# A change to a kernel

A Trainium2 kernel in raw Bass. Each change is traced through the code before it is run; then its result is given, and at the end why.

## The inputs

From the reference program:

~~~python
kernel_name = 'mk_cond_resid_d2_seqx_r2_c74ad0'
~~~

The reference program's inputs, by name, type and shape:

~~~text
x: float32 [16, 512, 512]
itok_B_0_8: int32 [16]
itok_B_0_7: int32 [16]
L0_cond_W1: float32 [10, 512, 128]
L0_cond_b1: float32 [10, 128]
L0_cond_W2: float32 [10, 128, 512]
L0_cond_b2: float32 [10, 512]
L0_cond_gamma: float32 [10, 512]
L0_cond_beta: float32 [10, 512]
L1_cond_W1: float32 [512, 2048]
L1_cond_b1: float32 [2048]
L1_cond_W2: float32 [2048, 384]
L1_cond_b2: float32 [384]
L1_cond_We: float32 [8, 2048, 128]
L1_cond_be: float32 [8, 128]
~~~

## The kernel

This version passes the check below.

~~~python
import numpy as np
import concourse.bass as bass
from concourse import mybir
P = 128
class Batch:
    def __init__(self, reg, offset):
        self.reg, self.offset = reg, offset
    def index(self):
        return self.reg + self.offset
    def count(self, per_batch, extra):
        return self.reg * per_batch + (self.offset * per_batch + extra)
def build(nc, xT, x, lang, expert, a_w1, a_b1, a_w2, a_b2, a_gamma, a_beta,
          m_w1, m_b1, m_w2, m_b2, m_we, m_be, out):
    f32, f32r, i32 = mybir.dt.float32, mybir.dt.float32r, mybir.dt.int32
    ALU, ACT = mybir.AluOpType, mybir.ActivationFunctionType
    EPS = 1e-5
    BATCHES, TOK, D = x.shape
    HID = m_b1.shape[0] * m_b1.shape[1]
    SHARED, PART = m_w2.shape[1], m_we.shape[-1]
    LANGS, EXPERTS = a_w1.shape[0], m_we.shape[0]
    KC = D // P
    TT = TOK // P
    HC = HID // P
    LAG = 2
    PAIRS = HC // 2
    def sb(name, shape, dt=f32):
        return nc.alloc_sbuf_tensor(name, shape, dt)
    w1_hi, w1_lo = (sb(f"w1_{h}", [P, HC, KC, P], f32r) for h in ("hi", "lo"))
    w2_hi, w2_lo = (sb(f"w2_{h}", [P, HC, D], f32r) for h in ("hi", "lo"))
    x1T_hi, x1T_lo = (sb(f"x1T_{h}", [P, KC, TOK], f32r) for h in ("hi", "lo"))
    g_raw = sb("g_raw", [P, 2, TOK])
    g_hi, g_lo = (sb(f"g_{h}", [P, 2, TOK], f32r) for h in ("hi", "lo"))
    x1 = sb("x1", [P, TT, D])
    resid = sb("resid", [P, TT, D])
    expert_raw = sb("expert_raw", [P, 2, 2, PART])
    m_bias = sb("m_bias", [P, D])
    m_b1_sb = sb("m_b1_sb", [P, HC])
    xT_raw = sb("xT_raw", [P, 2, TOK])
    xT_hi, xT_lo = (sb(f"xT_{h}", [P, 2, TOK], f32r) for h in ("hi", "lo"))
    x_sb = sb("x_sb", [P, TT, D])
    u = sb("u", [P, 2, D])
    a_w_raw = sb("a_w_raw", [P, 2, D])
    aw1_hi, aw1_lo = (sb(f"aw1_{h}", [P, KC, P], f32r) for h in ("hi", "lo"))
    aw2_hi, aw2_lo = (sb(f"aw2_{h}", [P, D], f32r) for h in ("hi", "lo"))
    h0_raw = xT_raw[:, 0, :]
    h0_hi, h0_lo = (sb(f"h0_{h}", [P, TOK], f32r) for h in ("hi", "lo"))
    b2_bc, gamma_bc, beta_bc = (sb(n, [P, D]) for n in ("b2_bc", "gamma_bc", "beta_bc"))
    a_b1_sb = sb("a_b1_sb", [P, 1])
    stats = sb("stats", [P, 6])
    mean_var = sb("mean_var", [P, 2, 2])
    var_eps = sb("var_eps", [P, 2])
    rstd = sb("rstd", [P, 2])
    spare = sb("spare", [P, 1])
    ones = sb("ones", [P, 1, 1])
    minus_half = sb("minus_half", [P, 1])
    ident = sb("ident", [P, P])
    w_raw = resid
    up = [nc.alloc_psum_tensor(f"up{n}", [P, TOK], f32) for n in range(2)]
    down = [nc.alloc_psum_tensor(f"down{t}", [P, D], f32) for t in range(TT)]
    aux = [nc.alloc_psum_tensor(f"aux{n}", [P, TOK], f32) for n in range(2)]
    def sem(name):
        return nc.alloc_semaphore(name)
    in_xT = [sem(f"in_xT{n}") for n in range(2)]
    in_x = [sem(f"in_x{t}") for t in range(TT)]
    in_aw = [sem(f"in_aw{n}") for n in range(2)]
    in_vec, in_b1, in_mb, in_const = sem("in_vec"), sem("in_b1"), sem("in_mb"), sem("in_const")
    in_e = [sem(f"in_e{n}") for n in range(2)]
    in_w = [sem(f"in_w{n}") for n in range(4)]
    out_done = [sem(f"out_done{t}") for t in range(TT)]
    pe_up, pe_down, pe_y = sem("pe_up"), sem("pe_down"), sem("pe_y")
    pe_a1, pe_a2, pe_tr = sem("pe_a1"), sem("pe_a2"), sem("pe_tr")
    act_g, act_ghi, act_xhi = sem("act_g"), sem("act_ghi"), sem("act_xhi")
    act_h0, act_h0hi, act_x1hi = sem("act_h0"), sem("act_h0hi"), sem("act_x1hi")
    dve_glo, dve_xlo, dve_h0lo, dve_x1lo = sem("dve_glo"), sem("dve_xlo"), sem("dve_h0lo"), sem("dve_x1lo")
    dve_u, dve_st, dve_mv, dve_var, dve_nrm, dve_out = (
        sem(n) for n in ("dve_u", "dve_st", "dve_mv", "dve_var", "dve_nrm", "dve_out"))
    pool_c, pool_ident, pool_aw, pool_awh = sem("pool_c"), sem("pool_ident"), sem("pool_aw"), sem("pool_awh")
    pool_xb, pool_rstd, pool_gm, pool_x1, pool_res = (
        sem(n) for n in ("pool_xb", "pool_rstd", "pool_gm", "pool_x1", "pool_res"))
    pool_eh, pool_e = sem("pool_eh"), sem("pool_e")
    act_whi, dve_w = sem("act_whi"), sem("dve_w")
    def raw(ap):
        return ap.bitcast(f32)
    def three_passes(eng, bank, a_hi, a_lo, b_hi, b_lo, first, last):
        eng.matmul(bank, a_hi, b_hi, start=first, stop=False)
        eng.matmul(bank, a_hi, b_lo, start=False, stop=False)
        return eng.matmul(bank, a_lo, b_hi, start=False, stop=last)
    def pe_up_step(eng, i, j):
        if j >= 2:
            eng.wait_ge(act_g, i.count(HC, j - 1))
        eng.wait_ge(dve_w, 2 * j + 1)
        for k in range(KC):
            if j == 0:
                eng.wait_ge(dve_x1lo, i.count(KC, k + 1))
            last = three_passes(eng, up[j % 2][:, :], w1_hi[:, j, k, :], w1_lo[:, j, k, :],
                                x1T_hi[:, k, :], x1T_lo[:, k, :], k == 0, k == KC - 1)
        last.then_inc(pe_up, 1)
    def pe_down_step(eng, i, j):
        if j == 0:
            eng.wait_ge(dve_out, i.count(TT, 0))
        eng.wait_ge(dve_w, 2 * j + 2)
        if j % 2 == 0:
            eng.wait_ge(pool_e, i.count(PAIRS, j // 2 + 1))
        eng.wait_ge(dve_glo, i.count(HC, j + 1))
        for t in range(TT):
            s = slice(t * P, (t + 1) * P)
            last = three_passes(eng, down[t][:, :], g_hi[:, j % 2, s], g_lo[:, j % 2, s],
                                w2_hi[:, j, :], w2_lo[:, j, :], j == 0, j == HC - 1)
            if j == HC - 1:
                last.then_inc(pe_y, 1)
            elif t == TT - 1:
                last.then_inc(pe_down, 1)
    def pe_adapter_up(eng, m, k):
        if k == 0:
            eng.wait_ge(pool_aw, m.count(2, 1))
        eng.wait_ge(dve_xlo, m.count(KC, k + 1))
        three_passes(eng, aux[0][:, :], aw1_hi[:, k, :], aw1_lo[:, k, :], xT_hi[:, k % 2, :],
                     xT_lo[:, k % 2, :], k == 0, k == KC - 1).then_inc(pe_a1, 1)
    def pe_adapter_down(eng, m, t):
        if t == 0:
            eng.wait_ge(pool_aw, m.count(2, 2))
            eng.wait_ge(dve_h0lo, m.count(1, 1))
        if t >= 2:
            eng.wait_ge(dve_u, m.count(TT, t - 1))
        s = slice(t * P, (t + 1) * P)
        three_passes(eng, aux[(t + 1) % 2][:, :], h0_hi[:, s], h0_lo[:, s],
                     aw2_hi[:, :], aw2_lo[:, :], True, True).then_inc(pe_a2, 1)
    def pe_transpose(eng, m, c):
        if c == 0:
            eng.wait_ge(pool_x1, m.count(TT, TT))
        if c >= 2:
            eng.wait_ge(dve_x1lo, m.count(KC, c - 1))
        for t in range(TT):
            last = eng.transpose(aux[(c + 1) % 2][:, t * P:(t + 1) * P],
                                 x1[:, t, c * P:(c + 1) * P], ident[:, :])
        last.then_inc(pe_tr, 1)
    def act_gelu(eng, i, j):
        eng.wait_ge(pe_up, i.count(HC, j + 1))
        eng.wait_ge(dve_glo, i.count(HC, max(j - 1, 0)))
        eng.activation(g_raw[:, j % 2, :], up[j % 2][:, :], ACT.Gelu,
                       bias=m_b1_sb[:, j:j + 1]).then_inc(act_g, 1)
    def act_gelu_hi(eng, i, j):
        eng.wait_ge(act_g, i.count(HC, j + 1))
        if j >= 2:
            eng.wait_ge(pe_down, i.count(HC - 1, j - 1))
        else:
            eng.wait_ge(pe_y, i.count(TT, 0))
        eng.copy(g_hi[:, j % 2, :], g_raw[:, j % 2, :]).then_inc(act_ghi, 1)
    def weight_tiles(j, n):
        slot = (2 * j + n) % 4
        if n == 0:
            return (w_raw[:, slot, :],
                    *(w[:, j, :, :].rearrange("p k n -> p (k n)") for w in (w1_hi, w1_lo)))
        return (w_raw[:, slot, 0:SHARED], w2_hi[:, j, 0:SHARED], w2_lo[:, j, 0:SHARED])
    def act_weights_hi(eng, j):
        for n in range(2):
            src, hi, _ = weight_tiles(j, n)
            eng.wait_ge(in_w[(2 * j + n) % 4], 16 * ((2 * j + n) // 4 + 1))
            eng.copy(hi, src).then_inc(act_whi, 1)
    def act_xT_hi(eng, m, k):
        eng.wait_ge(in_xT[k % 2], m.count(16 * KC // 2, 16 * (k // 2 + 1)))
        eng.wait_ge(pe_a1, m.count(KC, max(k - 1, 0)))
        eng.copy(xT_hi[:, k % 2, :], xT_raw[:, k % 2, :]).then_inc(act_xhi, 1)
    def act_relu(eng, m):
        eng.wait_ge(pe_a1, m.count(KC, KC))
        eng.wait_ge(dve_xlo, m.count(KC, KC))
        eng.wait_ge(in_b1, m.count(16, 16))
        eng.activation(h0_raw, aux[0][:, :], ACT.Relu, bias=a_b1_sb[:, 0:1]).then_inc(act_h0, 1)
        eng.wait_ge(act_h0, m.count(1, 1))
        eng.wait_ge(pe_a2, m.count(TT, 0))
        eng.copy(h0_hi[:, :], h0_raw).then_inc(act_h0hi, 1)
    def act_x1T_hi(eng, m, c):
        eng.wait_ge(pe_tr, m.count(KC, c + 1))
        eng.wait_ge(pe_up, m.count(HC, 0))
        eng.copy(x1T_hi[:, c, :], aux[(c + 1) % 2][:, :]).then_inc(act_x1hi, 1)
    def dve_gelu_lo(eng, i, j):
        eng.wait_ge(act_ghi, i.count(HC, j + 1))
        eng.tensor_tensor(g_lo[:, j % 2, :], g_raw[:, j % 2, :], raw(g_hi[:, j % 2, :]),
                          ALU.subtract).then_inc(dve_glo, 1)
    def dve_weights_lo(eng, j):
        for n in range(2):
            src, hi, lo = weight_tiles(j, n)
            eng.wait_ge(act_whi, 2 * j + n + 1)
            eng.tensor_tensor(lo, src, raw(hi), ALU.subtract).then_inc(dve_w, 1)
    def dve_xT_lo(eng, m, k):
        eng.wait_ge(act_xhi, m.count(KC, k + 1))
        eng.tensor_tensor(xT_lo[:, k % 2, :], xT_raw[:, k % 2, :], raw(xT_hi[:, k % 2, :]),
                          ALU.subtract).then_inc(dve_xlo, 1)
    def dve_relu_lo(eng, m):
        eng.wait_ge(act_h0hi, m.count(1, 1))
        eng.tensor_tensor(h0_lo[:, :], h0_raw, raw(h0_hi[:, :]), ALU.subtract).then_inc(dve_h0lo, 1)
    def dve_x1T_lo(eng, m, c):
        eng.wait_ge(act_x1hi, m.count(KC, c + 1))
        eng.tensor_tensor(x1T_lo[:, c, :], aux[(c + 1) % 2][:, :], raw(x1T_hi[:, c, :]),
                          ALU.subtract).then_inc(dve_x1lo, 1)
    def dve_moments(eng, m, t):
        s = t % 2
        eng.wait_ge(pe_a2, m.count(TT, t + 1))
        eng.wait_ge(pool_xb, m.count(2 * TT, 2 * t + 1))
        eng.tensor_tensor(u[:, s, :], aux[(t + 1) % 2][:, :], u[:, s, :], ALU.add).then_inc(dve_u, 1)
        eng.wait_ge(dve_u, m.count(TT, t + 1))
        eng.bn_stats(stats[:, :], u[:, s, :]).then_inc(dve_st, 1)
        eng.wait_ge(dve_st, m.count(TT, t + 1))
        eng.memset(spare[:, :], 0.0)
        eng.bn_aggr(mean_var[:, s, :], stats[:, :]).then_inc(dve_mv, 1)
        eng.wait_ge(dve_mv, m.count(TT, t + 1))
        eng.tensor_scalar(var_eps[:, s:s + 1], mean_var[:, s, 1:2], EPS, None, ALU.add).then_inc(dve_var, 1)
    def dve_normalise(eng, m, t):
        s = t % 2
        eng.wait_ge(pool_rstd, m.count(TT, t + 1))
        eng.tensor_scalar(u[:, s, :], u[:, s, :], mean_var[:, s, 0:1], rstd[:, s:s + 1],
                          ALU.subtract, ALU.mult).then_inc(dve_nrm, 1)
    def dve_output(eng, i, t):
        eng.wait_ge(pe_y, i.count(TT, t + 1))
        eng.wait_ge(pool_res, i.count(TT, t + 1))
        eng.tensor_tensor(resid[:, t, :], down[t][:, :], resid[:, t, :], ALU.add).then_inc(dve_out, 1)
    def pool_adapter_weights(eng, m, n):
        hi, lo = ((aw1_hi[:, :, :].rearrange("p k n -> p (k n)"), aw1_lo[:, :, :].rearrange("p k n -> p (k n)"))
                  if n == 0 else (aw2_hi[:, :], aw2_lo[:, :]))
        eng.wait_ge(in_aw[n], m.count(16, 16))
        eng.wait_ge(pe_a1 if n == 0 else pe_a2, m.count(KC if n == 0 else TT, 0))
        eng.tensor_tensor(hi, a_w_raw[:, n, :], ones[:, 0, :].to_broadcast([P, D]), ALU.mult).then_inc(pool_awh, 1)
        eng.wait_ge(pool_awh, m.count(2, n + 1))
        eng.tensor_tensor(lo, a_w_raw[:, n, :], raw(hi), ALU.subtract).then_inc(pool_aw, 1)
    def add_biases(eng, m, t):
        s = t % 2
        eng.wait_ge(in_x[t], m.count(16, 16))
        if t == 0:
            eng.wait_ge(in_vec, m.count(48, 48))
        eng.wait_ge(pool_x1, m.count(TT, max(t - 1, 0)))
        eng.tensor_tensor(u[:, s, :], x_sb[:, t, :], b2_bc[:, :], ALU.add).then_inc(pool_xb, 1)
        eng.wait_ge(pool_xb, m.count(2 * TT, 2 * t + 1))
        eng.tensor_tensor(x_sb[:, t, :], x_sb[:, t, :], beta_bc[:, :], ALU.add).then_inc(pool_xb, 1)
    def pool_rsqrt(eng, m, t):
        s = t % 2
        eng.wait_ge(dve_var, m.count(TT, t + 1))
        eng.wait_ge(dve_nrm, m.count(TT, max(t - 1, 0)))
        eng.tensor_tensor(rstd[:, s:s + 1], var_eps[:, s:s + 1], minus_half[:, :], ALU.pow).then_inc(pool_rstd, 1)
    def pool_finish(eng, m, t, has_last):
        s = t % 2
        eng.wait_ge(dve_nrm, m.count(TT, t + 1))
        eng.tensor_tensor(u[:, s, :], u[:, s, :], gamma_bc[:, :], ALU.mult).then_inc(pool_gm, 1)
        eng.wait_ge(pool_gm, m.count(TT, t + 1))
        eng.wait_ge(pool_xb, m.count(2 * TT, 2 * t + 2))
        if has_last:
            eng.wait_ge(pool_res, m.count(TT, 0))
        eng.wait_ge(pe_tr, m.count(KC, 0))
        eng.tensor_tensor(x1[:, t, :], u[:, s, :], x_sb[:, t, :], ALU.add).then_inc(pool_x1, 1)
    def pool_residual(eng, i, t):
        eng.wait_ge(pool_x1, i.count(TT, TT))
        eng.wait_ge(in_mb, i.count(16, 32))
        eng.wait_ge(out_done[t], i.count(16, 0))
        eng.tensor_tensor(resid[:, t, :], x1[:, t, :], m_bias[:, :], ALU.add).then_inc(pool_res, 1)
    def pool_expert(eng, m, p, has_last):
        js, cols = slice(2 * p, 2 * p + 2), slice(SHARED, D)
        eng.wait_ge(in_e[p % 2], m.count(16 * PAIRS // 2, 16 * (p // 2 + 1)))
        if has_last:
            last = Batch(m.reg, m.offset - 1)
            if p < PAIRS - 1:
                eng.wait_ge(pe_down, last.count(HC - 1, 2 * p + 2))
            else:
                eng.wait_ge(pe_y, last.count(TT, TT))
        eng.tensor_tensor(w2_hi[:, js, cols], expert_raw[:, p % 2, :, :], ones[:, :, :].to_broadcast([P, 2, PART]), ALU.mult).then_inc(pool_eh, 1)
        eng.wait_ge(pool_eh, m.count(PAIRS, p + 1))
        eng.tensor_tensor(w2_lo[:, js, cols], expert_raw[:, p % 2, :, :], raw(w2_hi[:, js, cols]),
                          ALU.subtract).then_inc(pool_e, 1)
    def load_xT(eng, m, k):
        if k < 2:
            eng.wait_ge(dve_xlo, m.count(KC, 0))
            if k == 0:
                eng.wait_ge(dve_h0lo, m.count(1, 0))
        else:
            eng.wait_ge(dve_xlo, m.count(KC, k - 1))
        eng.dma_start(xT_raw[:, k % 2, :], xT[m.index(), k, :, :]).then_inc(in_xT[k % 2], 16)
    def load_adapter(eng, m, language):
        eng.wait_ge(pool_aw, m.count(2, 0))
        eng.dma_start(a_w_raw[:, 0, :], a_w1[language, :, :]).then_inc(in_aw[0], 16)
        eng.dma_start(a_w_raw[:, 1, :], a_w2[language, :, :]).then_inc(in_aw[1], 16)
        eng.wait_ge(act_h0, m.count(1, 0))
        eng.dma_start(a_b1_sb[:, :], a_b1[language, :, :]).then_inc(in_b1, 16)
        eng.wait_ge(pool_x1, m.count(TT, 0))
        for dst, src in ((b2_bc, a_b2), (gamma_bc, a_gamma), (beta_bc, a_beta)):
            eng.dma_start(dst[:, :], src[language, :, :].to_broadcast([P, D])).then_inc(in_vec, 16)
    def load_x(eng, m):
        eng.wait_ge(pool_x1, m.count(TT, 0))
        for t in range(TT):
            eng.dma_start(x_sb[:, t, :], x[m.index(), t * P:(t + 1) * P, :]).then_inc(in_x[t], 16)
    def load_weights(eng, chunks):
        for j in chunks:
            for n in range(2):
                v = 2 * j + n
                if v >= 4:
                    eng.wait_ge(dve_w, v - 3)
                src = m_w1[j, :, :] if n == 0 else m_w2[j * P:(j + 1) * P, :]
                eng.dma_start(w_raw[:, v % 4, 0:src.shape[-1]], src).then_inc(in_w[v % 4], 16)
    def load_expert(eng, m, expert_id, p):
        eng.wait_ge(pool_e, m.count(PAIRS, max(p - 1, 0)))
        eng.dma_start(expert_raw[:, p % 2, :, :], m_we[expert_id, p, :, :, :]).then_inc(in_e[p % 2], 16)
    def load_expert_bias(eng, m, expert_id):
        eng.wait_ge(pool_res, m.count(TT, 0))
        eng.dma_start(m_bias[:, SHARED:D], m_be[expert_id, :, :].to_broadcast([P, PART])).then_inc(in_mb, 16)
    def store(eng, i, t):
        eng.wait_ge(dve_out, i.count(TT, t + 1))
        eng.dma_start(out[i.index(), t * P:(t + 1) * P, :], resid[:, t, :]).then_inc(out_done[t], 16)
    def ids(eng, m):
        language = eng.value_load(lang[0:1, bass.ds(m.index(), 1)], min_val=0, max_val=LANGS - 1)
        expert_id = eng.value_load(expert[0:1, bass.ds(m.index(), 1)], min_val=0, max_val=EXPERTS - 1)
        return language, expert_id
    first = Batch(0, 0)
    EARLY = 6
    def weights_at(j):
        return [w for w in (EARLY + 2 * j, EARLY + 2 * j + 1) if w < HC]
    XT, A1, RELU, A2, LN = 2, 3, 7, 8, 9
    def pe_iteration(eng, i, m):
        for j in range(HC):
            pe_up_step(eng, i, j)
            if m:
                if A1 <= j < A1 + KC:
                    pe_adapter_up(eng, m, j - A1)
                if A2 <= j < A2 + TT:
                    pe_adapter_down(eng, m, j - A2)
                if j >= HC - 2:
                    pe_transpose(eng, m, j - (HC - 2))
            if j >= LAG:
                pe_down_step(eng, i, j - LAG)
        pe_down_step_order = range(HC - LAG, HC)
        for j in pe_down_step_order:
            if m and j == HC - LAG:
                pe_transpose(eng, m, 2)
            if m and j == HC - LAG + 1:
                pe_transpose(eng, m, 3)
            pe_down_step(eng, i, j)
    def act_iteration(eng, i, m):
        for j in range(HC):
            act_gelu(eng, i, j)
            if m and XT <= j < XT + KC:
                act_xT_hi(eng, m, j - XT)
            if m and j == RELU:
                act_relu(eng, m)
            if m and j == HC - 1:
                act_x1T_hi(eng, m, 0)
                act_x1T_hi(eng, m, 1)
            act_gelu_hi(eng, i, j)
            if i is first:
                for w in weights_at(j):
                    act_weights_hi(eng, w)
        if m:
            act_x1T_hi(eng, m, 2)
            act_x1T_hi(eng, m, 3)
    def dve_iteration(eng, i, m):
        for j in range(HC):
            if m:
                if XT <= j < XT + KC:
                    dve_xT_lo(eng, m, j - XT)
                if j == RELU:
                    dve_relu_lo(eng, m)
                if LN < j <= LN + TT:
                    dve_normalise(eng, m, j - LN - 1)
                if LN <= j < LN + TT:
                    dve_moments(eng, m, j - LN)
                if j == HC - 1:
                    dve_x1T_lo(eng, m, 0)
                    dve_x1T_lo(eng, m, 1)
            dve_gelu_lo(eng, i, j)
            if i is first:
                for w in weights_at(j):
                    dve_weights_lo(eng, w)
        if m:
            dve_x1T_lo(eng, m, 2)
            dve_x1T_lo(eng, m, 3)
        for t in range(TT):
            dve_output(eng, i, t)
    def pool_iteration(eng, i, m):
        if not m:
            for t in range(TT):
                pool_residual(eng, i, t)
            return
        for j in range(HC):
            if j < 2:
                pool_adapter_weights(eng, m, j)
            if i is first and j < 4:
                for p in ((2,), (3, 4), (5, 6), (7,))[j]:
                    pool_expert(eng, first, p, False)
            if j == 2 and i is not first:
                for t in range(TT):
                    pool_residual(eng, i, t)
            if j in (4, 5):
                add_biases(eng, m, j - 4)
            if i is first and j == LN:
                eng.wait_ge(dve_w, 2 * HC)
                for t in range(TT):
                    pool_residual(eng, i, t)
            if LN < j <= LN + TT:
                t = j - LN - 1
                pool_finish(eng, m, t, True)
                if t + 2 < TT:
                    add_biases(eng, m, t + 2)
            if LN <= j < LN + TT:
                pool_rsqrt(eng, m, j - LN)
            if j >= 4 and j % 2 == 0:
                pool_expert(eng, m, (j - 4) // 2, True)
        for p in range((HC - 4) // 2, PAIRS):
            pool_expert(eng, m, p, True)
    def sp_iteration(eng, i, m, first_expert=None):
        if m:
            language, expert_id = ids(eng, m)
            load_xT(eng, m, 0)
            load_xT(eng, m, 1)
            if i is first:
                load_weights(eng, weights_at(0))
                load_expert(eng, first, first_expert, 2)
                load_expert(eng, first, first_expert, 3)
            load_adapter(eng, m, language)
            load_x(eng, m)
            if i is first:
                load_expert(eng, first, first_expert, 4)
                load_weights(eng, weights_at(1))
                load_expert(eng, first, first_expert, 5)
                load_expert(eng, first, first_expert, 6)
                load_weights(eng, weights_at(2))
                load_expert(eng, first, first_expert, 7)
            load_xT(eng, m, 2)
            if i is first:
                load_weights(eng, weights_at(3))
            load_xT(eng, m, 3)
            if i is first:
                load_weights(eng, weights_at(4))
            load_expert(eng, m, expert_id, 0)
            load_expert(eng, m, expert_id, 1)
            for p in range(2, PAIRS):
                load_expert(eng, m, expert_id, p)
            load_expert_bias(eng, m, expert_id)
        for t in range(TT):
            store(eng, i, t)
    def run(eng, iteration, *of_first):
        iteration(eng, first, Batch(0, 1), *of_first)
        with eng.Fori(1, BATCHES - 1) as reg:
            iteration(eng, Batch(reg, 0), Batch(reg, 1))
        iteration(eng, Batch(0, BATCHES - 1), None)
    block_ctx = nc.Block()
    with block_ctx as block:
        @block.sync
        def _(eng):
            load_xT(eng, first, 0)
            load_xT(eng, first, 1)
            language, expert_id = ids(eng, first)
            load_adapter(eng, first, language)
            load_xT(eng, first, 2)
            load_xT(eng, first, 3)
            load_x(eng, first)
            load_weights(eng, range(EARLY))
            load_expert(eng, first, expert_id, 0)
            load_expert(eng, first, expert_id, 1)
            eng.dma_start(m_b1_sb[:, :], m_b1).then_inc(in_const, 16)
            eng.dma_start(m_bias[:, 0:SHARED], m_b2.to_broadcast([P, SHARED])).then_inc(in_mb, 16)
            load_expert_bias(eng, first, expert_id)
            run(eng, sp_iteration, expert_id)
            for t in range(TT):
                eng.wait_ge(out_done[t], 16 * BATCHES)
        @block.tensor
        def _(eng):
            for k in range(KC):
                pe_adapter_up(eng, first, k)
            for t in range(TT):
                pe_adapter_down(eng, first, t)
            eng.wait_ge(pool_ident, 1)
            for c in range(KC):
                pe_transpose(eng, first, c)
            run(eng, pe_iteration)
        @block.scalar
        def _(eng):
            for k in range(KC):
                act_xT_hi(eng, first, k)
            act_relu(eng, first)
            for j in range(EARLY):
                act_weights_hi(eng, j)
            for c in range(KC):
                act_x1T_hi(eng, first, c)
            eng.wait_ge(in_const, 16)
            run(eng, act_iteration)
        @block.vector
        def _(eng):
            for k in range(KC):
                dve_xT_lo(eng, first, k)
            dve_relu_lo(eng, first)
            for t in range(TT + 1):
                if 2 <= t < TT:
                    add_biases(eng, first, t)
                if t < TT:
                    dve_moments(eng, first, t)
                if t > 0:
                    dve_normalise(eng, first, t - 1)
            for j in range(EARLY):
                dve_weights_lo(eng, j)
            for c in range(KC):
                dve_x1T_lo(eng, first, c)
            run(eng, dve_iteration)
        @block.gpsimd
        def _(eng):
            eng.memset(minus_half[:, :], -0.5).then_inc(pool_c, 1)
            eng.memset(ident[:, :], 0.0).then_inc(pool_c, 1)
            eng.memset(ones[:, :, :], 1.0).then_inc(pool_c, 1)
            eng.wait_ge(pool_c, 3)
            eng.affine_select(out=ident[:, :], in_=ident[:, :], compare_op=ALU.not_equal, fill=1.0,
                              base=0, pattern=[[-1, P]], channel_multiplier=1).then_inc(pool_ident, 1)
            pool_adapter_weights(eng, first, 0)
            pool_adapter_weights(eng, first, 1)
            add_biases(eng, first, 0)
            add_biases(eng, first, 1)
            for t in range(TT + 1):
                if t < TT:
                    pool_rsqrt(eng, first, t)
                if t > 0:
                    pool_finish(eng, first, t - 1, False)
            pool_expert(eng, first, 0, False)
            pool_expert(eng, first, 1, False)
            run(eng, pool_iteration)
def kernel(x, itok_B_0_8, itok_B_0_7, L0_cond_W1, L0_cond_b1, L0_cond_W2, L0_cond_b2,
           L0_cond_gamma, L0_cond_beta, L1_cond_W1, L1_cond_b1, L1_cond_W2, L1_cond_b2,
           L1_cond_We, L1_cond_be):
    import concourse.bacc as bacc
    from concourse.bass_utils import run_bass_kernel_spmd
    B, S, D = x.shape
    L, _, A = L0_cond_W1.shape
    HID = L1_cond_W1.shape[1]
    E, _, PART = L1_cond_We.shape
    KC, HC = D // P, HID // P
    c = np.ascontiguousarray
    arrays = {
        "xT": c(np.asarray(x).transpose(0, 2, 1).reshape(B, KC, P, S)),
        "x": c(x),
        "lang": c(np.asarray(itok_B_0_8).reshape(1, B)),
        "expert": c(np.asarray(itok_B_0_7).reshape(1, B)),
        "a_w1": c(np.asarray(L0_cond_W1).reshape(L, KC, P, A).transpose(0, 2, 1, 3).reshape(L, P, KC * A)),
        "a_b1": c(np.asarray(L0_cond_b1).reshape(L, A, 1)),
        "a_w2": c(L0_cond_W2),
        "a_b2": c(np.asarray(L0_cond_b2).reshape(L, 1, D)),
        "a_gamma": c(np.asarray(L0_cond_gamma).reshape(L, 1, D)),
        "a_beta": c(np.asarray(L0_cond_beta).reshape(L, 1, D)),
        "m_w1": c(np.asarray(L1_cond_W1).reshape(KC, P, HC, P).transpose(2, 1, 0, 3).reshape(HC, P, KC * P)),
        "m_b1": c(np.asarray(L1_cond_b1).reshape(HC, P).T),
        "m_w2": c(L1_cond_W2),
        "m_b2": c(np.asarray(L1_cond_b2).reshape(1, D - PART)),
        "m_we": c(np.asarray(L1_cond_We).reshape(E, HC // 2, 2, P, PART).transpose(0, 1, 3, 2, 4)),
        "m_be": c(np.asarray(L1_cond_be).reshape(E, 1, PART)),
    }
    nc = bacc.Bacc("TRN2", target_bir_lowering=False, num_devices=1, dynamic_dma_scratch_size=256)
    args = [nc.dram_tensor(n, a.shape, mybir.dt.from_np(a.dtype), kind="ExternalInput").ap()
            for n, a in arrays.items()]
    out = nc.dram_tensor("out", (B, S, D), mybir.dt.float32, kind="ExternalOutput").ap()
    build(nc, *args, out)
    return run_bass_kernel_spmd(nc, [arrays], core_ids=[0]).results[0]["out"]
~~~

## The check

Each version is built for the chip and then run in the instruction-level simulator with its race detector on. The run must end, and the outputs must be finite and agree with the reference within bounds. A version can fail by a data race, a semaphore race, a deadlock, NaN or inf, wrong values, a read of memory that it has not written, or a refusal by the build. The simulator fills memory that was never written with NaN and refuses most reads of bytes that still belong to an earlier tile.

## Change 1, to the kernel above

~~~diff
--- before.py
+++ after.py
@@ -38,7 +38,6 @@
     xT_raw = sb("xT_raw", [P, 2, TOK])
     xT_hi, xT_lo = (sb(f"xT_{h}", [P, 2, TOK], f32r) for h in ("hi", "lo"))
     x_sb = sb("x_sb", [P, TT, D])
-    u = sb("u", [P, 2, D])
     a_w_raw = sb("a_w_raw", [P, 2, D])
     aw1_hi, aw1_lo = (sb(f"aw1_{h}", [P, KC, P], f32r) for h in ("hi", "lo"))
     aw2_hi, aw2_lo = (sb(f"aw2_{h}", [P, D], f32r) for h in ("hi", "lo"))
@@ -47,9 +46,9 @@
     b2_bc, gamma_bc, beta_bc = (sb(n, [P, D]) for n in ("b2_bc", "gamma_bc", "beta_bc"))
     a_b1_sb = sb("a_b1_sb", [P, 1])
     stats = sb("stats", [P, 6])
-    mean_var = sb("mean_var", [P, 2, 2])
-    var_eps = sb("var_eps", [P, 2])
-    rstd = sb("rstd", [P, 2])
+    mean_var = sb("mean_var", [P, TT, 2])
+    var_eps = sb("var_eps", [P, TT])
+    rstd = sb("rstd", [P, TT])
     spare = sb("spare", [P, 1])
     ones = sb("ones", [P, 1, 1])
     minus_half = sb("minus_half", [P, 1])
@@ -72,11 +71,10 @@
     act_g, act_ghi, act_xhi = sem("act_g"), sem("act_ghi"), sem("act_xhi")
     act_h0, act_h0hi, act_x1hi = sem("act_h0"), sem("act_h0hi"), sem("act_x1hi")
     dve_glo, dve_xlo, dve_h0lo, dve_x1lo = sem("dve_glo"), sem("dve_xlo"), sem("dve_h0lo"), sem("dve_x1lo")
-    dve_u, dve_st, dve_mv, dve_var, dve_nrm, dve_out = (
-        sem(n) for n in ("dve_u", "dve_st", "dve_mv", "dve_var", "dve_nrm", "dve_out"))
-    pool_c, pool_ident, pool_aw, pool_awh = sem("pool_c"), sem("pool_ident"), sem("pool_aw"), sem("pool_awh")
-    pool_xb, pool_rstd, pool_gm, pool_x1, pool_res = (
-        sem(n) for n in ("pool_xb", "pool_rstd", "pool_gm", "pool_x1", "pool_res"))
+    dve_u, dve_st, dve_mv, dve_var, dve_gm, dve_x1, dve_out = (
+        sem(n) for n in ("dve_u", "dve_st", "dve_mv", "dve_var", "dve_gm", "dve_x1", "dve_out"))
+    pool_c, pool_ident, aw_split, aw_rounded = sem("pool_c"), sem("pool_ident"), sem("aw_split"), sem("aw_rounded")
+    pool_xb, pool_rstd, pool_res = sem("pool_xb"), sem("pool_rstd"), sem("pool_res")
     pool_eh, pool_e = sem("pool_eh"), sem("pool_e")
     act_whi, dve_w = sem("act_whi"), sem("dve_w")
     def raw(ap):
@@ -112,13 +110,13 @@
                 last.then_inc(pe_down, 1)
     def pe_adapter_up(eng, m, k):
         if k == 0:
-            eng.wait_ge(pool_aw, m.count(2, 1))
+            eng.wait_ge(aw_split, m.count(2, 1))
         eng.wait_ge(dve_xlo, m.count(KC, k + 1))
         three_passes(eng, aux[0][:, :], aw1_hi[:, k, :], aw1_lo[:, k, :], xT_hi[:, k % 2, :],
                      xT_lo[:, k % 2, :], k == 0, k == KC - 1).then_inc(pe_a1, 1)
     def pe_adapter_down(eng, m, t):
         if t == 0:
-            eng.wait_ge(pool_aw, m.count(2, 2))
+            eng.wait_ge(aw_split, m.count(2, 2))
             eng.wait_ge(dve_h0lo, m.count(1, 1))
         if t >= 2:
             eng.wait_ge(dve_u, m.count(TT, t - 1))
@@ -127,7 +125,7 @@
                      aw2_hi[:, :], aw2_lo[:, :], True, True).then_inc(pe_a2, 1)
     def pe_transpose(eng, m, c):
         if c == 0:
-            eng.wait_ge(pool_x1, m.count(TT, TT))
+            eng.wait_ge(dve_x1, m.count(TT, TT))
         if c >= 2:
             eng.wait_ge(dve_x1lo, m.count(KC, c - 1))
         for t in range(TT):
@@ -194,60 +192,50 @@
         eng.tensor_tensor(x1T_lo[:, c, :], aux[(c + 1) % 2][:, :], raw(x1T_hi[:, c, :]),
                           ALU.subtract).then_inc(dve_x1lo, 1)
     def dve_moments(eng, m, t):
-        s = t % 2
         eng.wait_ge(pe_a2, m.count(TT, t + 1))
-        eng.wait_ge(pool_xb, m.count(2 * TT, 2 * t + 1))
-        eng.tensor_tensor(u[:, s, :], aux[(t + 1) % 2][:, :], u[:, s, :], ALU.add).then_inc(dve_u, 1)
+        eng.wait_ge(pool_xb, m.count(2 * TT, 2 * t + 2))
+        eng.tensor_tensor(x1[:, t, :], aux[(t + 1) % 2][:, :], x1[:, t, :], ALU.add).then_inc(dve_u, 1)
         eng.wait_ge(dve_u, m.count(TT, t + 1))
-        eng.bn_stats(stats[:, :], u[:, s, :]).then_inc(dve_st, 1)
+        eng.bn_stats(stats[:, :], x1[:, t, :]).then_inc(dve_st, 1)
         eng.wait_ge(dve_st, m.count(TT, t + 1))
         eng.memset(spare[:, :], 0.0)
-        eng.bn_aggr(mean_var[:, s, :], stats[:, :]).then_inc(dve_mv, 1)
+        eng.bn_aggr(mean_var[:, t, :], stats[:, :]).then_inc(dve_mv, 1)
         eng.wait_ge(dve_mv, m.count(TT, t + 1))
-        eng.tensor_scalar(var_eps[:, s:s + 1], mean_var[:, s, 1:2], EPS, None, ALU.add).then_inc(dve_var, 1)
-    def dve_normalise(eng, m, t):
-        s = t % 2
+        eng.tensor_scalar(var_eps[:, t:t + 1], mean_var[:, t, 1:2], EPS, None, ALU.add).then_inc(dve_var, 1)
+        eng.scalar_tensor_tensor(out=x1[:, t, :], in0=x1[:, t, :], scalar=mean_var[:, t, 0:1],
+                                 in1=gamma_bc[:, :], op0=ALU.subtract, op1=ALU.mult).then_inc(dve_gm, 1)
+    def dve_finish(eng, m, t):
         eng.wait_ge(pool_rstd, m.count(TT, t + 1))
-        eng.tensor_scalar(u[:, s, :], u[:, s, :], mean_var[:, s, 0:1], rstd[:, s:s + 1],
-                          ALU.subtract, ALU.mult).then_inc(dve_nrm, 1)
+        eng.wait_ge(dve_gm, m.count(TT, t + 1))
+        eng.scalar_tensor_tensor(out=x1[:, t, :], in0=x1[:, t, :], scalar=rstd[:, t:t + 1],
+                                 in1=x_sb[:, t, :], op0=ALU.mult, op1=ALU.add).then_inc(dve_x1, 1)
     def dve_output(eng, i, t):
         eng.wait_ge(pe_y, i.count(TT, t + 1))
         eng.wait_ge(pool_res, i.count(TT, t + 1))
         eng.tensor_tensor(resid[:, t, :], down[t][:, :], resid[:, t, :], ALU.add).then_inc(dve_out, 1)
-    def pool_adapter_weights(eng, m, n):
+    def split_adapter_weights(eng, m, n):
         hi, lo = ((aw1_hi[:, :, :].rearrange("p k n -> p (k n)"), aw1_lo[:, :, :].rearrange("p k n -> p (k n)"))
                   if n == 0 else (aw2_hi[:, :], aw2_lo[:, :]))
         eng.wait_ge(in_aw[n], m.count(16, 16))
         eng.wait_ge(pe_a1 if n == 0 else pe_a2, m.count(KC if n == 0 else TT, 0))
-        eng.tensor_tensor(hi, a_w_raw[:, n, :], ones[:, 0, :].to_broadcast([P, D]), ALU.mult).then_inc(pool_awh, 1)
-        eng.wait_ge(pool_awh, m.count(2, n + 1))
-        eng.tensor_tensor(lo, a_w_raw[:, n, :], raw(hi), ALU.subtract).then_inc(pool_aw, 1)
-    def add_biases(eng, m, t):
-        s = t % 2
+        eng.tensor_tensor(hi, a_w_raw[:, n, :], ones[:, 0, :].to_broadcast([P, D]), ALU.mult).then_inc(aw_rounded, 1)
+        eng.wait_ge(aw_rounded, m.count(2, n + 1))
+        eng.tensor_tensor(lo, a_w_raw[:, n, :], raw(hi), ALU.subtract).then_inc(aw_split, 1)
+    def pool_biases(eng, m, t):
         eng.wait_ge(in_x[t], m.count(16, 16))
         if t == 0:
             eng.wait_ge(in_vec, m.count(48, 48))
-        eng.wait_ge(pool_x1, m.count(TT, max(t - 1, 0)))
-        eng.tensor_tensor(u[:, s, :], x_sb[:, t, :], b2_bc[:, :], ALU.add).then_inc(pool_xb, 1)
+            if m is not first:
+                eng.wait_ge(pool_res, m.count(TT, 0))
+            eng.wait_ge(pe_tr, m.count(KC, 0))
+        eng.tensor_tensor(x1[:, t, :], x_sb[:, t, :], b2_bc[:, :], ALU.add).then_inc(pool_xb, 1)
         eng.wait_ge(pool_xb, m.count(2 * TT, 2 * t + 1))
         eng.tensor_tensor(x_sb[:, t, :], x_sb[:, t, :], beta_bc[:, :], ALU.add).then_inc(pool_xb, 1)
     def pool_rsqrt(eng, m, t):
-        s = t % 2
         eng.wait_ge(dve_var, m.count(TT, t + 1))
-        eng.wait_ge(dve_nrm, m.count(TT, max(t - 1, 0)))
-        eng.tensor_tensor(rstd[:, s:s + 1], var_eps[:, s:s + 1], minus_half[:, :], ALU.pow).then_inc(pool_rstd, 1)
-    def pool_finish(eng, m, t, has_last):
-        s = t % 2
-        eng.wait_ge(dve_nrm, m.count(TT, t + 1))
-        eng.tensor_tensor(u[:, s, :], u[:, s, :], gamma_bc[:, :], ALU.mult).then_inc(pool_gm, 1)
-        eng.wait_ge(pool_gm, m.count(TT, t + 1))
-        eng.wait_ge(pool_xb, m.count(2 * TT, 2 * t + 2))
-        if has_last:
-            eng.wait_ge(pool_res, m.count(TT, 0))
-        eng.wait_ge(pe_tr, m.count(KC, 0))
-        eng.tensor_tensor(x1[:, t, :], u[:, s, :], x_sb[:, t, :], ALU.add).then_inc(pool_x1, 1)
+        eng.tensor_tensor(rstd[:, t:t + 1], var_eps[:, t:t + 1], minus_half[:, :], ALU.pow).then_inc(pool_rstd, 1)
     def pool_residual(eng, i, t):
-        eng.wait_ge(pool_x1, i.count(TT, TT))
+        eng.wait_ge(dve_x1, i.count(TT, TT))
         eng.wait_ge(in_mb, i.count(16, 32))
         eng.wait_ge(out_done[t], i.count(16, 0))
         eng.tensor_tensor(resid[:, t, :], x1[:, t, :], m_bias[:, :], ALU.add).then_inc(pool_res, 1)
@@ -273,16 +261,17 @@
             eng.wait_ge(dve_xlo, m.count(KC, k - 1))
         eng.dma_start(xT_raw[:, k % 2, :], xT[m.index(), k, :, :]).then_inc(in_xT[k % 2], 16)
     def load_adapter(eng, m, language):
-        eng.wait_ge(pool_aw, m.count(2, 0))
+        eng.wait_ge(aw_split, m.count(2, 0))
         eng.dma_start(a_w_raw[:, 0, :], a_w1[language, :, :]).then_inc(in_aw[0], 16)
         eng.dma_start(a_w_raw[:, 1, :], a_w2[language, :, :]).then_inc(in_aw[1], 16)
+    def load_vectors(eng, m, language):
         eng.wait_ge(act_h0, m.count(1, 0))
         eng.dma_start(a_b1_sb[:, :], a_b1[language, :, :]).then_inc(in_b1, 16)
-        eng.wait_ge(pool_x1, m.count(TT, 0))
+        eng.wait_ge(dve_x1, m.count(TT, 0))
         for dst, src in ((b2_bc, a_b2), (gamma_bc, a_gamma), (beta_bc, a_beta)):
             eng.dma_start(dst[:, :], src[language, :, :].to_broadcast([P, D])).then_inc(in_vec, 16)
     def load_x(eng, m):
-        eng.wait_ge(pool_x1, m.count(TT, 0))
+        eng.wait_ge(dve_x1, m.count(TT, 0))
         for t in range(TT):
             eng.dma_start(x_sb[:, t, :], x[m.index(), t * P:(t + 1) * P, :]).then_inc(in_x[t], 16)
     def load_weights(eng, chunks):
@@ -307,7 +296,7 @@
         expert_id = eng.value_load(expert[0:1, bass.ds(m.index(), 1)], min_val=0, max_val=EXPERTS - 1)
         return language, expert_id
     first = Batch(0, 0)
-    EARLY = 6
+    EARLY = 4
     def weights_at(j):
         return [w for w in (EARLY + 2 * j, EARLY + 2 * j + 1) if w < HC]
     XT, A1, RELU, A2, LN = 2, 3, 7, 8, 9
@@ -354,8 +343,6 @@
                     dve_xT_lo(eng, m, j - XT)
                 if j == RELU:
                     dve_relu_lo(eng, m)
-                if LN < j <= LN + TT:
-                    dve_normalise(eng, m, j - LN - 1)
                 if LN <= j < LN + TT:
                     dve_moments(eng, m, j - LN)
                 if j == HC - 1:
@@ -365,6 +352,8 @@
             if i is first:
                 for w in weights_at(j):
                     dve_weights_lo(eng, w)
+            if m and LN <= j < LN + TT:
+                dve_finish(eng, m, j - LN)
         if m:
             dve_x1T_lo(eng, m, 2)
             dve_x1T_lo(eng, m, 3)
@@ -377,24 +366,20 @@
             return
         for j in range(HC):
             if j < 2:
-                pool_adapter_weights(eng, m, j)
+                split_adapter_weights(eng, m, j)
             if i is first and j < 4:
                 for p in ((2,), (3, 4), (5, 6), (7,))[j]:
                     pool_expert(eng, first, p, False)
             if j == 2 and i is not first:
                 for t in range(TT):
                     pool_residual(eng, i, t)
-            if j in (4, 5):
-                add_biases(eng, m, j - 4)
-            if i is first and j == LN:
+            if i is first and j == LN - 2:
                 eng.wait_ge(dve_w, 2 * HC)
                 for t in range(TT):
                     pool_residual(eng, i, t)
-            if LN < j <= LN + TT:
-                t = j - LN - 1
-                pool_finish(eng, m, t, True)
-                if t + 2 < TT:
-                    add_biases(eng, m, t + 2)
+            biases = LN - 1 if i is first else 4
+            if biases <= j < biases + TT:
+                pool_biases(eng, m, j - biases)
             if LN <= j < LN + TT:
                 pool_rsqrt(eng, m, j - LN)
             if j >= 4 and j % 2 == 0:
@@ -411,6 +396,7 @@
                 load_expert(eng, first, first_expert, 2)
                 load_expert(eng, first, first_expert, 3)
             load_adapter(eng, m, language)
+            load_vectors(eng, m, language)
             load_x(eng, m)
             if i is first:
                 load_expert(eng, first, first_expert, 4)
@@ -447,6 +433,7 @@
             load_adapter(eng, first, language)
             load_xT(eng, first, 2)
             load_xT(eng, first, 3)
+            load_vectors(eng, first, language)
             load_x(eng, first)
             load_weights(eng, range(EARLY))
             load_expert(eng, first, expert_id, 0)
@@ -480,18 +467,18 @@
             run(eng, act_iteration)
         @block.vector
         def _(eng):
-            for k in range(KC):
-                dve_xT_lo(eng, first, k)
+            dve_xT_lo(eng, first, 0)
+            dve_xT_lo(eng, first, 1)
+            eng.wait_ge(pool_c, 3)
+            split_adapter_weights(eng, first, 0)
+            dve_xT_lo(eng, first, 2)
+            dve_xT_lo(eng, first, 3)
+            split_adapter_weights(eng, first, 1)
             dve_relu_lo(eng, first)
-            for t in range(TT + 1):
-                if 2 <= t < TT:
-                    add_biases(eng, first, t)
-                if t < TT:
-                    dve_moments(eng, first, t)
-                if t > 0:
-                    dve_normalise(eng, first, t - 1)
-            for j in range(EARLY):
-                dve_weights_lo(eng, j)
+            for t in range(TT):
+                dve_moments(eng, first, t)
+                dve_weights_lo(eng, t)
+                dve_finish(eng, first, t)
             for c in range(KC):
                 dve_x1T_lo(eng, first, c)
             run(eng, dve_iteration)
@@ -503,15 +490,10 @@
             eng.wait_ge(pool_c, 3)
             eng.affine_select(out=ident[:, :], in_=ident[:, :], compare_op=ALU.not_equal, fill=1.0,
                               base=0, pattern=[[-1, P]], channel_multiplier=1).then_inc(pool_ident, 1)
-            pool_adapter_weights(eng, first, 0)
-            pool_adapter_weights(eng, first, 1)
-            add_biases(eng, first, 0)
-            add_biases(eng, first, 1)
-            for t in range(TT + 1):
-                if t < TT:
-                    pool_rsqrt(eng, first, t)
-                if t > 0:
-                    pool_finish(eng, first, t - 1, False)
+            for t in range(TT):
+                pool_biases(eng, first, t)
+            for t in range(TT):
+                pool_rsqrt(eng, first, t)
             pool_expert(eng, first, 0, False)
             pool_expert(eng, first, 1, False)
             run(eng, pool_iteration)
~~~

### Trace

1. Hunks in order.
- `u` is removed, and `mean_var`, `var_eps`, `rstd` grow from 2 to TT columns.
- Semaphores: `dve_nrm`, `pool_gm`, `pool_x1`, `pool_aw`, `pool_awh` go. `dve_gm`, `dve_x1`, `aw_split`, `aw_rounded` come.
- PE waits on the adapter up, the adapter down and the transpose are renamed to `aw_split` and `dve_x1`.
- `dve_moments` works in `x1[:, t, :]` and ends with a `scalar_tensor_tensor` that centres and scales by gamma. `dve_finish` replaces `dve_normalise` and `pool_finish`.
- `split_adapter_weights` is renamed and also called from Vector. `pool_biases` writes `x1` instead of `u`. `pool_rsqrt` loses a wait.
- `load_adapter` is split into itself and `load_vectors`.
- `EARLY` goes from 6 to 4.
- DVE iteration: `dve_finish` comes after the gelu low part and any weights.
- Pool iteration: residuals of the first trip move from j = 9 to j = 7; biases run at j = 8..11 (first) or 4..7.
- SP iteration and prologue: `load_vectors` calls are added.
- Vector prologue: adapter splits are interleaved, and one `dve_weights_lo(eng, t)` runs per t. Pool prologue: biases, then rsqrt.

2. Shapes. `pe_transpose` runs c = 0..3 and the loop is over KC, so KC = 4 and D = 512. The pool list `((2,), (3, 4), (5, 6), (7,))` with pairs 0 and 1 done early needs PAIRS of at least 8, so HC is at least 16. In the passing code, `EARLY` 6 and `weights_at(0)` to `weights_at(4)` cover chunks 6..15, and all HC chunks must be loaded, so HC = 16. The `up`, `down` and `aux` tensors are 2 + TT + 2 banks of 512 fp32; the Trainium skill's PSUM page gives 8 banks per partition. TT = 4 fits that and makes the new per-t weight calls cover chunks 0..3.

3. Normalisation on Vector. Could `bn_aggr` overwrite a `mean_var` still being read? Each t has its own column. Batch m writes column t only after waits on `dve_u` and `dve_st` of m; the earlier reader incremented `dve_gm`, on which `dve_finish` of that earlier t waited. The in-place chain on `x1` is ordered: `dve_u` is waited before `bn_stats`, `dve_mv` before both readers of the statistics, `dve_gm` before `dve_finish`. The gamma operation rewrites `x1` after `bn_stats`, which `eng.wait_ge(dve_st, ...)` completed. This holds.

4. Inputs of the new operands. `gamma_bc` is filled under `in_vec`; Pool waits for 48 at t = 0 before the `pool_xb` increments on which Vector waits (`2 * t + 2`). `x_sb` plus beta is likewise under `2 * t + 2`. Overwriting these for the next batch waits on `dve_x1` at m.count(TT, 0), the last reader. All operands lie in SBUF except `aux`, the single PSUM input of the first add.

5. `x1` written earlier by `pool_biases`. Its earlier readers are the transposes and `pool_residual`. The lines `eng.wait_ge(pool_res, m.count(TT, 0))` and `eng.wait_ge(pe_tr, m.count(KC, 0))` at t = 0 cover them. For m = Batch(0, 1) the values are 4 and 4. In the first trip the residuals are at j = 7 and the biases at j = 8, so Pool's own order permits it. The removed `dve_nrm` wait guarded the two-slot `rstd`; column t is now rewritten only after `dve_var` of the next batch, whose increments follow the earlier `dve_finish`.

6. `aw_rounded` and `aw_split` come from Vector for batch 0 and from Pool afterwards. Pool's first increment waits on `in_aw[0]` at 32, and that load waits `aw_split` ≥ 2, so Vector's increments have landed. `ones` is covered by `eng.wait_ge(pool_c, 3)`, placed before the first split.

7. `EARLY = 4`. Who loads which chunk now? The prologue `load_weights(eng, range(EARLY))` loads 0..3. By `weights_at(j)`, j = 0 gives 4, 5; j = 1 gives 6, 7; j = 2 gives 8, 9; j = 3 gives 10, 11; j = 4 gives 12, 13; j = 5 gives 14, 15. ACT and DVE call `weights_at(j)` for every j in `range(HC)`, so both process 14 and 15 at j = 5.

8. On SP, the calls in `sp_iteration` are `weights_at(0)`, `weights_at(1)`, `weights_at(2)`, `weights_at(3)` and `weights_at(4)`, the last after `load_xT(eng, m, 3)`. The hunk there adds only `load_vectors`, and the next hunk's line offset (447 to 433, against 411 to 396 plus one added line) leaves no room for a further call. No line loads chunks 14 and 15.

9. Following it. At j = 5 of the first trip, `act_weights_hi(eng, 14)` has v = 28, slot 0, and waits `in_w[0]` ≥ 16 * (28 // 4 + 1) = 128. Slot 0 received v = 0, 4, 8, 12, 16, 20, 24: seven loads, 112. No other line increments `in_w[0]`. ACT stops for ever.

10. Who stands behind it? DVE waits `act_whi` ≥ 29 for chunk 14 and stops. Pool at j = 7 waits `dve_w` ≥ 32, which stands at 28. PE cannot pass up step 6, whose `act_g` wait asks for gelu 4 (count 5, met), and then stalls at later steps because gelu 6 never runs. SP stalls in the expert loads or at `store`. Nothing can release ACT.

11. Correctness of step 9 depends on the queue reaching j = 5. Are there earlier stalls? SP loads v = 8 once `dve_w` ≥ 5, met by the prologue's four chunks (8). `load_xT(eng, m, 2)` needs `dve_xlo` 5, reached at DVE j = 2, and chunks 10, 11 are wanted only at j = 3. `load_xT(eng, m, 3)` needs 6, reached at j = 3 before that trip's weights; chunks 12, 13 are wanted at j = 4. In the prologue, `dve_finish(0)` needs `pool_rstd` 1, after four `pool_biases`, which need only loads. So the first five trips proceed.

12. Weighing. The arithmetic rewrite is ordered by the waits named above, and the SBUF total changes by a net reduction, since `u` is gone. The forecast is a hang on every schedule: ACT waits for 128 on a semaphore that ends at 112, because the lowered `EARLY` moves two chunks to `weights_at(5)`, which SP never loads.

Verdict before the run: it deadlocks (chance of passing: 3 in 100).

### Result

The version deadlocked.

~~~text
DeadlockException: Deadlock detected!
simulate(): machine quiescent with 17 timeline(s) still parked — deadlock:
  core 0 I-2312: parked on SemWait { wait: SyncWait { sync_type: semaphore, id: 114, ant_name: Some("in_w0"), wait_mode: sem_ge_imm, wait_value: Some(128), wait_reg: None }, receive_overhead_ns: 8 }
  core 0 I-2878: parked on SemWait { wait: SyncWait { sync_type: semaphore, id: 154, ant_name: Some("act_whi"), wait_mode: sem_ge_imm, wait_value: Some(29), wait_reg: None }, receive_overhead_ns: 7 }
[cut]
~~~

## Trying a fix

Steps 7 to 9 found it: `I-2312`, parked on `in_w0` ≥ 128, is ACT's `act_weights_hi(eng, 14)`, and `I-2878`, parked on `act_whi` ≥ 29, is Vector's matching wait. `EARLY = 4` set it off. SP must also load `weights_at(5)`.

~~~diff
--- before.py
+++ after.py
@@ -412,4 +412,5 @@
             if i is first:
                 load_weights(eng, weights_at(4))
+                load_weights(eng, weights_at(5))
             load_expert(eng, m, expert_id, 0)
             load_expert(eng, m, expert_id, 1)
~~~

The added call brings `in_w[0]` to 128 and lets `dve_w` reach 32, which Pool awaits at j = 7. Its four loads wait for `dve_w` 25 to 28, reached at DVE j = 4, independently of the expert loads that follow on SP. No storage is added. What remains is a hidden fault in the rewritten normalisation or Pool order from j = 8 on, which the first run never reached; its waits trace through cleanly. Chance of passing: 91 in 100.

The patched version passed the check.

The run confirms that the added call closes the fault, and the check found no later one behind it; the patched version was not run on a chip. The patch cures the fault and keeps `EARLY = 4`. By the code, a call right after `load_expert(eng, m, expert_id, 1)` would also do, since that load needs only `pool_e` 8, which Pool reaches at j = 3; that placement was not run.

## Why change 1 failed

The code decides this: every chunk that ACT and DVE take from `weights_at(j)` must also be loaded on the SP queue. ACT and DVE derive their lists by calling it for each `j in range(HC)`, while SP names its arguments by hand. In the original kernel `EARLY = 6` left `weights_at(5)` empty, which protected the five printed calls.

By the code, a chip would hang as well, since the increment does not exist in the program; that is not run.

The trace in hindsight. The forecast was right, and steps 7 to 9 decided it.

Step 10 is false in "PE cannot pass up step 6": ACT finishes gelu 5 before it parks, so `act_g` is 6. Up steps 6 and 7 ask for 5 and 6 and pass; step 8 asks for 7 and stops. The same line already called the count of 5 "met".

Step 2 inferred HC = 16 from loop bounds; the two wait values agree with it. Step 8 rested partly on hunk offsets, and its recount holds (-15, then -14). The result settles the doubt of step 11 about an earlier stall. The ordering in steps 3 to 6 fits the patched version, which passed with those lines untouched.

To carry over. When a change lowers a prologue count from which several queues derive their remaining work, list the items each queue handles: a loop over all trips extends by itself, while hand-written calls on the loading queue do not.
